# A change to a kernel

A Trainium2 kernel in raw Bass. Each change is traced through the code before it is run; then its result is given, and at the end why.

## The inputs

The reference program's inputs, by name, type and shape:

~~~text
L0_attn_a_up_x: float32 [8, 256, 128]
L0_attn_a_W_up: float32 [128, 256]
L0_attn_a_b_up: float32 [256]
L0_attn_a_conv_w: float32 [128, 3]
L0_attn_a_conv_b: float32 [128]
L0_attn_a_W_delta: float32 [128, 128]
L0_attn_a_b_delta: float32 [128]
L0_attn_a_W_B: float32 [128, 64]
L0_attn_a_b_B: float32 [64]
L0_attn_a_W_C: float32 [128, 64]
L0_attn_a_b_C: float32 [64]
L0_attn_a_A_log: float32 [128, 64]
L0_attn_a_D_skip: float32 [128]
L0_attn_a_W_down: float32 [128, 128]
L0_attn_a_b_down: float32 [128]
L0_attn_b_Wq: float32 [128, 128]
L0_attn_b_Wk: float32 [128, 128]
L0_attn_b_Wv: float32 [128, 128]
L0_attn_b_Wo: float32 [128, 128]
L0_attn_b_bo: float32 [128]
L0_ffn_Wqkv: float32 [6, 128, 3072]
L0_ffn_q_scale: float32 [6, 64]
L0_ffn_k_scale: float32 [6, 64]
L0_ffn_Wo: float32 [6, 1024, 128]
L0_ffn_ln_g: float32 [6, 128]
L0_ffn_ln_b: float32 [6, 128]
L0_ffn_W1: float32 [6, 128, 682]
L0_ffn_b1: float32 [6, 682]
L0_ffn_W2: float32 [6, 341, 128]
L0_ffn_b2: float32 [6, 128]
L1_attn_a_beta: float32 [16]
L1_attn_a_Wq: float32 [128, 128]
L1_attn_a_bq: float32 [128]
L1_attn_a_Wk: float32 [128, 128]
L1_attn_a_bk: float32 [128]
L1_attn_a_Wv: float32 [128, 128]
L1_attn_a_bv: float32 [128]
L1_attn_a_Wo: float32 [128, 128]
L1_attn_a_bo: float32 [128]
L1_attn_b_Wq: float32 [128, 128]
L1_attn_b_Wk: float32 [128, 128]
L1_attn_b_Wv: float32 [128, 128]
L1_attn_b_Wo: float32 [128, 128]
L1_attn_b_bo: float32 [128]
L1_ffn_w_gate: float32 [352, 128]
L1_ffn_w_up: float32 [352, 128]
L1_ffn_w_down: float32 [128, 352]
~~~

## The kernel

This version passes the check below. Parts that the changes do not touch are left out, as marked.

~~~python
from contextlib import ExitStack
import numpy as np
import concourse.bass as bass
from concourse import mybir
F32 = mybir.dt.float32
BF16 = mybir.dt.bfloat16
U32 = mybir.dt.uint32
ACT = mybir.ActivationFunctionType
ALU = mybir.AluOpType
AX = mybir.AxisListType
P = 128
B, L, C = 8, 256, 128
T = B * L
TT = T // P
BANK = 512
LN_EPS = 1e-5
def view(ap, dims, off=0):
    return bass.AP(ap.tensor, ap.offset + off, [list(ap.ap[0])] + [list(d) for d in dims])
def need(eng, sem, value):
    if isinstance(value, int) and value <= 0:
        return
    eng.wait_ge(sem, value)
class Mem:
    def __init__(self, nc, tag):
        self.nc, self.tag, self.ctx = nc, tag, ExitStack()
    def __enter__(self):
        self.ctx.__enter__()
        return self
    def __exit__(self, *a):
        return self.ctx.__exit__(*a)
    def sb(self, name, shape, dt=F32):
        return self.ctx.enter_context(self.nc.sbuf_tensor(f"{self.tag}_{name}", shape, dt))
    def ps(self, name, shape, dt=F32):
        return self.ctx.enter_context(self.nc.psum_tensor(f"{self.tag}_{name}", shape, dt))
    def block(self):
        return self.ctx.enter_context(self.nc.Block())
class Net:
    def __init__(self, nc, dram, out, root):
        self.nc, self.d, self.out, self.root = nc, dram, out, root
        self.xT = root.sb("xT", [P, B, L])
        self.zT = root.sb("zT", [P, B, L])
        self.ident = root.sb("ident", [P, P])
        self.identb = root.sb("identb", [P, P], BF16)
# ... lines 44 to 49 stand in the diff
        self.past = []
    def sem(self, name):
        self.in_use.append(self.nc.alloc_semaphore(name))
        return self.in_use[-1]
    def next_sublayer(self):
        self.past, self.in_use = self.in_use, []
    def release_past(self):
        for sem in self.past:
            self.nc.release_semaphore(sem)
        self.past = []
def load_stream(net):
    nc = net.nc
    with Mem(nc, "load") as m:
        xtok = m.sb("xtok", [P, TT, C])
        ptr = [m.ps(f"ptr{i}", [P, BANK]) for i in range(4)]
        x_in, ident_ok, turned, const_ok = (net.sem(f"load_{n}") for n in ("x_in", "ident_ok", "turned", "const_ok"))
        block = m.block()
        @block.sync
        def _(sp):
            sp.dma_start(xtok[:, :, :], net.d["x"].rearrange("b (h p) c -> p (b h) c", p=P)).then_inc(x_in, 16)
        @block.gpsimd
        def _(pool):
            nc.gpsimd.memset(net.ident[:, :], 0.0).then_inc(const_ok, 1)
            nc.gpsimd.memset(net.mean[:, :], 1.0 / C)
            nc.gpsimd.memset(net.ones[:, :], 1.0)
            pool.wait_ge(const_ok, 1)
            nc.gpsimd.affine_select(out=net.ident[:, :], in_=net.ident[:, :], compare_op=ALU.not_equal, fill=1.0,
                                    base=0, pattern=[[-1, P]], channel_multiplier=1).then_inc(ident_ok, 1)
        @block.tensor
        def _(pe):
            pe.wait_ge(ident_ok, 1)
            pe.wait_ge(x_in, 16)
            for t in range(TT):
                ins = nc.tensor.transpose(ptr[t // 4][:, t % 4 * P:(t % 4 + 1) * P], xtok[:, t, :], net.ident[:, :])
                if t % 4 == 3:
                    ins.then_inc(turned, 1)
        @block.scalar
        def _(act):
            act.wait_ge(ident_ok, 1)
            nc.scalar.activation(net.identb[:, :], net.ident[:, :], ACT.Copy)
        @block.vector
# ... lines 91 to 96 stand in the diff
def store_stream(net):
    nc = net.nc
    with Mem(nc, "store") as m:
        xtok = m.sb("xtok", [P, TT, C])
        ptr = [m.ps(f"ptr{i}", [P, BANK]) for i in range(4)]
        turned, copied, stored = (net.sem(f"store_{n}") for n in ("turned", "copied", "stored"))
        out_v = net.out.rearrange("b (h p) c -> p (b h) c", p=P)
        block = m.block()
        @block.tensor
        def _(pe):
            for t in range(TT):
                ins = nc.tensor.transpose(ptr[t // 4][:, t % 4 * P:(t % 4 + 1) * P],
                                          net.xT[:, t // 2, t % 2 * P:(t % 2 + 1) * P], net.ident[:, :])
                if t % 4 == 3:
                    ins.then_inc(turned, 1)
        @block.vector
        def _(dve):
            for q in range(4):
                dve.wait_ge(turned, q + 1)
                nc.vector.tensor_copy(xtok[:, 4 * q:4 * q + 4, :].rearrange("p t c -> p (t c)"), ptr[q][:, :]).then_inc(copied, 1)
        @block.sync
        def _(sp):
            for q in range(4):
                sp.wait_ge(copied, q + 1)
                sp.dma_start(out_v[:, 4 * q:4 * q + 4, :], xtok[:, 4 * q:4 * q + 4, :]).then_inc(stored, 16)
            sp.wait_ge(stored, 64)
SEED = float(0x5F3759DF)
ROOT_STEPS = 10
def inverse_root(nc, dve, sem, done, x, y, t):
    nc.vector.tensor_scalar(y[0].bitcast(U32), x.bitcast(U32), -0.5, SEED, ALU.mult, ALU.add).then_inc(sem, 1)
    for i in range(3):
        old, new = y[i % 2], y[(i + 1) % 2]
        dve.wait_ge(sem, done + 3 * i + 1)
        nc.vector.scalar_tensor_tensor(t[0], old, -0.5, old, ALU.mult, ALU.mult).then_inc(sem, 1)
        dve.wait_ge(sem, done + 3 * i + 2)
        nc.vector.tensor_tensor(t[1], t[0], x, ALU.mult).then_inc(sem, 1)
        dve.wait_ge(sem, done + 3 * i + 3)
        nc.vector.scalar_tensor_tensor(new, t[1], 1.5, old, ALU.add, ALU.mult).then_inc(sem, 1)
def pool_root_step(nc, step, x, y, t):
    if step == 0:
        return nc.gpsimd.tensor_scalar(y[0].bitcast(U32), x.bitcast(U32), -0.5, SEED, ALU.mult, ALU.add)
    i, part = divmod(step - 1, 4)
    old, new = y[i % 2], y[(i + 1) % 2]
    if part == 0:
        return nc.gpsimd.tensor_tensor(t[0], old, old, ALU.mult)
    if part == 1:
        return nc.gpsimd.tensor_tensor(t[1], t[0], x, ALU.mult)
# ... lines 144 to 217 stand in the diff
    for c in chunks:
        act.wait_ge(s["mag_ready"], c + 1)
        nc.scalar.activation(part("ex", c), part("mag", c), ACT.Exp, scale=-1.0).then_inc(s["ex_ready"], 1)
def softplus_ln(nc, act, s, t, chunks):
    part = lambda n, c: t[n][:, c * BANK:(c + 1) * BANK]
    for c in chunks:
        act.wait_ge(s["w1_ready"], c + 1)
        nc.scalar.activation(part("lnw", c), part("w", c), ACT.Ln).then_inc(s["lnw_ready"], 1)
def softplus_dve(nc, dve, s, t, chunks, out):
    part = lambda n, c: t[n][:, c * BANK:(c + 1) * BANK]
    for c in chunks:
        dve.wait_ge(s["pre_ready"], c + 1)
        nc.vector.scalar_tensor_tensor(part("mag", c), part("pre", c), -1.0, part("pre", c), ALU.mult, ALU.max).then_inc(s["mag_ready"], 1)
    for c in chunks:
        dve.wait_ge(s["ex_ready"], c + 1)
        nc.vector.tensor_scalar(part("w", c), part("ex", c), 1.0, None, ALU.add).then_inc(s["w1_ready"], 1)
        dve.wait_ge(s["w1_ready"], c + 1)
        nc.vector.scalar_tensor_tensor(part("err", c), part("w", c), -1.0, part("ex", c), ALU.add, ALU.subtract).then_inc(s["err_ready"], 1)
    for c in chunks:
        dve.wait_ge(s["lnw_ready"], c + 1)
        dve.wait_ge(s["err_ready"], c + 1)
        nc.vector.tensor_tensor(part("tail", c), part("lnw", c), part("err", c), ALU.subtract).then_inc(s["tail_ready"], 1)
        dve.wait_ge(s["tail_ready"], c + 1)
        nc.vector.scalar_tensor_tensor(out(c), part("pre", c), 0.0, part("tail", c), ALU.max, ALU.add).then_inc(s["sp_ready"], 1)
DI, NS, TAPS = 128, 64, 3
NQ = T // BANK
SEQ_Q = BANK // L
def mamba(net, tag):
    nc, d = net.nc, net.d
    p_ = "L0_attn_a_"
    with Mem(nc, tag) as m:
# ... lines 249 to 256 left out
        parts = [m.sb(f"parts{i}", [3 * 32, 2, T], BF16) for i in range(2)]
        pick = m.sb("pick", [3 * 32, 32], BF16)
# ... lines 259 to 263 left out
        w_in, cols_in = net.sem(f"{tag}_w_in"), net.sem(f"{tag}_cols_in")
# ... lines 265 to 275 left out
        with Mem(nc, f"{tag}_in") as mi:
# ... lines 277 to 281 left out
            rest = [mi.sb(f"rest{i}", [P, T]) for i in range(3)]
            low = [mi.sb(f"low{i}", [P, T], BF16) for i in range(3)]
            sp_ = {n: mi.sb(f"sp_{n}", [P, T]) for n in ("pre", "mag", "ex", "w", "err", "lnw", "tail")}
            p_left, p_right, p_delta, p_bc = ([mi.ps(f"p_{n}{i}", [P, BANK]) for i in range(2)] for n in ("left", "right", "delta", "bc"))
            names = ("pad_ok up_ready left_ready right_ready conv0 conv1 conv2 x_ready delta_up pre_ready "
                     "bc_up bc_ready low_ready rest_ready parts_in a_ready mag_ready ex_ready w1_ready err_ready lnw_ready tail_ready sp_ready").split()
            s = {n: net.sem(f"{tag}_{n}") for n in names}
# ... lines 289 to 305 left out
            def _(pe):
# ... lines 307 to 312 left out
                def down(q):
# ... lines 314 to 317 left out
                    nc.tensor.matmul(p_bc[q % 2][:, :], w_bc[:, :], chunk(x, q), start=True, stop=True).then_inc(s["bc_up"], 1)
# ... lines 319 to 327 left out
            def _(act):
# ... lines 329 to 342 left out
                for q in range(NQ):
                    act.wait_ge(s["bc_up"], q + 1)
                    nc.scalar.activation(rest[0][:, q * BANK:(q + 1) * BANK], p_bc[q % 2][:, :], ACT.Identity, bias=cols[:, 4:5]).then_inc(s["bc_ready"], 1)
                    nc.scalar.activation(part(sp_["pre"], q), p_delta[q % 2][:, :], ACT.Identity, bias=cols[:, 3:4]).then_inc(s["pre_ready"], 1)
                for k in range(3):
# ... lines 348 to 350 left out
                    nc.scalar.activation(low[k][:, :], rest[k][:, :], ACT.Copy).then_inc(s["low_ready"], 1)
# ... lines 352 to 354 left out
            def _(dve):
# ... lines 356 to 358 left out
                for k in range(3):
                    nc.vector.tensor_copy(pick[32 * k:32 * k + 32, :], net.identb[0:32, 0:32])
                for q in range(NQ):
                    dve.wait_ge(s["left_ready"], q + 1)
                    tap = lambda k: left[:, SEQ_Q * q:SEQ_Q * (q + 1), k:k + L]
                    pair = lambda t: t[:, q % 2, :].rearrange("p (b l) -> p b l", b=SEQ_Q)
                    need(dve, s["x_ready"], q - 1)
                    nc.vector.tensor_scalar(pair(c0), tap(2), cols[:, 7:8], cols[:, 2:3], ALU.mult, ALU.add).then_inc(s["conv0"], 1)
                    dve.wait_ge(s["conv0"], q + 1)
                    nc.vector.scalar_tensor_tensor(pair(c1), tap(1), cols[:, 6:7], pair(c0), ALU.mult, ALU.add).then_inc(s["conv1"], 1)
                    dve.wait_ge(s["conv1"], q + 1)
                    nc.vector.scalar_tensor_tensor(pair(c2), tap(0), cols[:, 5:6], pair(c1), ALU.mult, ALU.add).then_inc(s["conv2"], 1)
# ... lines 371 to 377 left out
        with Mem(nc, f"{tag}_scan") as ms:
# ... lines 379 to 391 left out
            decay = [ms.ps(f"decay{i}", [P, BANK]) for i in range(2)]
            p_b = [ms.ps(f"p_b{i}", [P, BANK]) for i in range(2)]
            p_c = [ms.ps(f"p_c{i}", [P, BANK]) for i in range(2)]
            p_y = [ms.ps(f"p_y{i}", [P, BANK]) for i in range(CH)]
            names = "first_ok b_spread c_spread b_ready c_ready decayed driven scanned hc_dve hc_pool summed y_ready gate_ready down_ready".split()
            s = {n: net.sem(f"{tag}_scan_{n}") for n in names}
# ... lines 398 to 418 left out
            def _(pe):
                def spread_b(g):
# ... lines 421 to 424 left out
                    nc.tensor.matmul(p_b[g % 2][:, :], view(pick[:, n % 32:n % 32 + 1], [[0, P]]), parts[0][:, n // 32, q * BANK:(q + 1) * BANK],
                                     start=True, stop=True).then_inc(s["b_spread"], 1)
                def spread_c(g):
# ... lines 428 to 434 left out
                    nc.tensor.matmul(p_c[g % 2][:, :], view(pick[:, n % 32:n % 32 + 1], [[0, P]]), parts[1][:, n // 32, q * BANK:(q + 1) * BANK],
                                     start=True, stop=True).then_inc(s["c_spread"], 1)
                def add_y(g):
# ... lines 438 to 441 left out
                    nc.tensor.matmul(p_y[g % CH][:, :], net.ident[:, :], hc[:, g % RING, :], start=c < CH, stop=c >= ALL - CH,
                                     skip_group_check=True).then_inc(s["summed"], 1)
# ... lines 444 to 457 left out
            def _(act):
                act.wait_ge(s["first_ok"], 1)
                tail = lambda t, q: chunk(t, q).rearrange("p (b l) -> p b l", b=SEQ_Q)[:, :, 1:]
                def copy_b(g):
# ... lines 462 to 465 left out
                    nc.scalar.activation(b_all[:, g % AHEAD, :], p_b[g % 2][:, :], ACT.Copy).then_inc(s["b_ready"], 1)
                def decays(g):
# ... lines 468 to 470 left out
                    nc.scalar.activation(decay[g % 2][:, :].rearrange("p (b l) -> p b l", b=SEQ_Q)[:, :, 1:], tail(delta, columns(g)), ACT.Exp,
                                         scale=a_neg[:, state(g):state(g) + 1]).then_inc(s["decayed"], 1)
                def copy_c(g):
                    act.wait_ge(s["c_spread"], g + 1)
                    need(act, s["hc_pool"], pool_count(g) - 2)
                    nc.scalar.activation(c_all[:, pool_count(g) % 2, :], p_c[g % 2][:, :], ACT.Copy).then_inc(s["c_ready"], 1)
# ... lines 477 to 485 left out
            def _(pool):
# ... lines 487 to 492 left out
                def times_c(g):
                    pool.wait_ge(s["c_ready"], pool_count(g))
                    pool.wait_ge(s["scanned"], g + 1)
                    if g >= RING:
                        pool.wait_ge(s["summed"], sums_through[g - RING])
# ... lines 498 to 503 left out
            def _(dve):
# ... lines 505 to 507 left out
                def scan(g):
# ... lines 509 to 513 left out
                    nc.vector.tensor_tensor_scan(h[:, g % RING, :], decay[g % 2][:, :], drive[:, g % AHEAD, :], 0.0,
                                                 ALU.mult, ALU.add).then_inc(s["scanned"], 1)
                def times_c(g):
                    dve.wait_ge(s["scanned"], g + 1)
                    dve.wait_ge(s["c_spread"], g + 1)
                    if g >= RING:
                        dve.wait_ge(s["summed"], sums_through[g - RING])
                    nc.vector.tensor_tensor(hc[:, g % RING, :], h[:, g % RING, :], p_c[g % 2][:, :], ALU.mult).then_inc(s["hc_dve"], 1)
                def finish(half):
                    for j in range(CH):
                        q = CH * half + j
                        dve.wait_ge(s["summed"], sums_through[ALL * (half + 1) - CH + j])
                        need(dve, s["gate_ready"], q - 1)
                        nc.vector.scalar_tensor_tensor(y[:, q % 2, :], chunk(x, q), d_skip[:, :], p_y[j][:, :], ALU.mult, ALU.add).then_inc(s["y_ready"], 1)
# ... lines 528 to 536 left out
                for q in range(NQ):
                    dve.wait_ge(s["down_ready"], q + 1)
                    nc.vector.scalar_tensor_tensor(chunk(net.xT, q), (p_b[q % 2] if q < 2 else p_c[q % 2])[:, :], b_down[:, :], chunk(net.xT, q),
                                                   ALU.add, ALU.add)
# ... lines 541 to 543 left out
WIN = 32
# ... lines 545 to 548 left out
QB = 64
KW = QB + WIN
PAIRS = HEADS // 2
COUPLES = 4
NU = 2 * COUPLES
PR_RING = 6
# ... lines 555 to 569 left out
def local_transformer(net, tag):
    nc, d = net.nc, net.d
    with Mem(nc, tag) as m:
# ... lines 573 to 582 left out
        s = {n: net.sem(f"{tag}_{n}") for n in "wqkv_in0 wqkv_in1 wo_in w1_in w2_in cols_in const_in".split()}
        WPARTS = 6
        def load_wqkv(sp, k, part):
            own = slice(part * BANK, (part + 1) * BANK)
# ... lines 587 to 617 left out
        sq = m.sb("sq", [P, 2, BANK])
# ... lines 619 to 637 left out
        var = m.sb("var", [P, 2])
        newton = m.sb("newton", [P, 2, 2, 7])
        diag = m.sb("diag", [P, 2, P])
        xn = m.sb("xn", [P, L])
        g = m.sb("g", [P, 3, L])
        pj = [m.ps(f"pj{i}", [P, BANK]) for i in range(2)]
        fb = m.ps("fb", [P, BANK])
        tb = [[m.ps(f"tb{i}{j}", [P, BANK]) for j in range(2)] for i in range(2)]
        ob = m.ps("ob", [P, BANK])
        names = ("consts rope_ok pad_ok xs_ready projected squared summed_sq rotated summed v_projected v_ready v_moved0 v_moved1 "
                 "root_steps scaled var_in probs_turned probs_copied qk_turned qk_copied scored maxed exped weighted "
                 "pv_ready sum_inv o_copied wo_ready z1_ready xs2_ready centred squared2 var_ready std_steps diag_ready spread "
                 "xn0_ready xn_ready up_ready gelu_ready g_ready down_ready z_ready").split()
        s.update({n: net.sem(f"{tag}_{n}") for n in names})
# ... lines 652 to 663 left out
        def before(ring, step, seq, banks):
            at = next(i for i, e in enumerate(ring) if (e[0], e[2]) == step)
            for i in range(at - banks, at - banks * len(ring), -banks):
                kind, lag, j = ring[i % len(ring)]
                other = seq + ring[at][1] - lag + i // len(ring)
# ... lines 669 to 718 left out
        def _(pool):
# ... lines 720 to 733 left out
            def scaled_rope(k):
                for which in range(2):
                    own = qkscale[:, k, which, :]
                    nc.gpsimd.tensor_tensor(rope[:, k, :, 2 * which, :], rope0[:, :, 2 * which, :],
                                            view(own, [[0, 2], [1, DH]]), ALU.mult)
                    nc.gpsimd.tensor_tensor(rope[:, k, :, 2 * which + 1, :].rearrange("p t (a c) -> p t a c", a=2),
                                            rope0[:, :, 2 * which + 1, :].rearrange("p t (a c) -> p t a c", a=2),
                                            view(own, [[0, 2], [-DH // 2, 2], [1, DH // 2]], DH // 2),
                                            ALU.mult).then_inc(s["rope_ok"], 1)
            def add_parts(a, par, u):
                pool.wait_ge(s["rotated"], QK_UNITS * a + u + 1)
                nc.gpsimd.tensor_tensor(qk[:, u, :], qk[:, u, :], rb[:, u % 2, :], ALU.add).then_inc(s["summed"], 1)
            def scale(a, par, u):
                pool.wait_ge(s["root_steps"], ROOT_ALL * a + ROOT_ALL)
                pool.wait_ge(s["summed"], QK_UNITS * a + u + 1)
                r = view(rinv[:, u * 8:(u + 1) * 8], [[1, 8], [0, DH]])
                nc.gpsimd.tensor_tensor(heads8(qk[:, u, :]), heads8(qk[:, u, :]), r, ALU.mult).then_inc(s["scaled"], 1)
            def root(a, par, step):
# ... lines 752 to 759 left out
            def norm_p(c, par, k):
                pool.wait_ge(s["sum_inv"], COUPLES * c + k // 2 + 1)
                at = pr[:, (NU * c + k) % PR_RING, :, WIN:WIN + KW]
                nc.gpsimd.tensor_tensor(at, at, view(rsum[:, k // 2, k % 2, 0:1], [[1, 4], [0, KW]]), ALU.mult).then_inc(s["weighted"], 1)
            def iteration(run):
                run(add_parts, 2, 6)
                run(root, 2, 0)
                run(root, 2, 1)
                run(root, 2, 2)
                run(root, 2, 3)
                run(root, 2, 4)
                run(add_parts, 2, 7)
                run(root, 2, 5)
                run(root, 2, 6)
                run(root, 2, 7)
                run(root, 2, 8)
                run(root, 2, 9)
                run(norm_p, 3, 0)
                run(norm_p, 3, 1)
                run(root, 2, 10)
                run(norm_p, 3, 2)
                run(root, 2, 11)
                run(norm_p, 3, 3)
                run(root, 2, 12)
                run(root, 2, 13)
                run(scale, 2, 0)
                run(scale, 2, 1)
# ... lines 787 to 809 left out
        def _(pe):
# ... lines 811 to 857 left out
            def turn_probs(c, par, kk):
                banks = free_pair("probs", c, kk)
                pe.wait_ge(s["weighted"], NU * c + 2 * kk + 2)
                for h in range(2):
                    for i in range(4):
                        for low in range(2):
                            rows, at = slice(low * QB, (low + 1) * QB), (4 * h + i) * QB
# ... lines 865 to 879 left out
            def turn_qk(b, par, j):
                banks = free_pair("qk", b, j)
                pe.wait_ge(s["scaled"], QK_UNITS * b + 2 * j + 2)
                for half in range(2):
                    for i in range(4):
                        for low in range(2):
                            rows, at = slice(low * QB, (low + 1) * QB), (4 * half + i) * QB
# ... lines 887 to 897 left out
            def centre(e, par, _):
                pe.wait_ge(s["xs2_ready"], 2 * e + 2)
                pe.wait_ge(s["z1_ready"], e + 1)
                nc.tensor.matmul(fb[:, 0:L], net.center[:, :], xs2[:, :], start=True, stop=True).then_inc(s["centred"], 1)
            def variance(e, par, _):
                pe.wait_ge(s["squared2"], e + 1)
                for t in range(2):
                    ins = nc.tensor.matmul(fb[:, L + t:L + t + 1], sq2[:, t * P:(t + 1) * P], net.mean[:, :], start=True, stop=True)
                ins.then_inc(s["var_ready"], 1)
            def spread(e, par, _):
# ... lines 908 to 910 left out
                ins.then_inc(s["spread"], 1)
# ... lines 912 to 969 left out
        def _(act):
            def square(a, par, u):
                act.wait_ge(s["projected"], QK_UNITS * a + u + 1)
                need(act, s["summed_sq"], QK_UNITS * a + u - 1)
                nc.scalar.activation(sq[:, u % 2, :], projection_bank("rotated", u)[:, :], ACT.Square).then_inc(s["squared"], 1)
            def copy_v(b, par, j):
# ... lines 976 to 980 left out
                nc.scalar.activation(v[:, par, j // 2, j % 2 * 8:(j % 2 + 1) * 8, :], heads8(projection_bank("v_ready", j)[:, :]),
                                     ACT.Copy).then_inc(s["v_ready"], 1)
# ... lines 983 to 991 left out
            def copy_probs(c, par, j):
# ... lines 993 to 995 left out
                nc.scalar.activation(prT[:, kk % PT_RING, low, :], pair_of_banks("probs", kk)[low][:, :], ACT.Copy).then_inc(s["probs_copied"], 1)
            def copy_qk(b, par, i):
# ... lines 998 to 1003 left out
                nc.scalar.activation((qT, kT)[which][:, par, :, first:first + QB],
                                     pair_of_banks("qk", j)[low][:, :].rearrange("p (a t) -> p a t", t=QB), ACT.Copy).then_inc(s["qk_copied"], 1)
            def square2(e, par, _):
                act.wait_ge(s["centred"], e + 1)
                nc.scalar.activation(sq2[:, :], fb[:, 0:L], ACT.Square)
                nc.scalar.activation(cen[:, :], fb[:, 0:L], ACT.Copy).then_inc(s["squared2"], 1)
# ... lines 1010 to 1074 left out
        def _(dve):
            z = net.zT
            def shift_in(n, par, _):
# ... lines 1078 to 1081 left out
                for own, to, count in ((slice(0, h), 0, L), (slice(h, C), 1, L - 1)):
                    nc.vector.tensor_reduce(xs[own, par, to:to + count], z[own, n % B, 0:count].rearrange("p (t o) -> p t o", o=1),
                                            AX.X, ALU.add).then_inc(s["xs_ready"], 1)
            def rotate(a, par, u):
                t, which, dep = u // 4, u // 2 % 2, a // B
                bank = projection_bank("rotated", u)
                dve.wait_ge(s["squared"], QK_UNITS * a + u + 1)
# ... lines 1089 to 1099 left out
            def sum_squares(a, par, u):
                dve.wait_ge(s["squared"], QK_UNITS * a + u + 1)
                if u == 0:
                    need(dve, s["root_steps"], ROOT_ALL * (a - 2) + 1)
                nc.vector.tensor_reduce(ss[:, par, 8 * u:8 * u + 8], heads8(sq[:, u % 2, :]), AX.X, ALU.add).then_inc(s["summed_sq"], 1)
            def maxima(c, par, k):
                dve.wait_ge(s["scored"], COUPLES * c + k // 2 + 1)
                scores = pair_of_banks("score", k // 2)[k % 2]
                nc.vector.tensor_reduce(nmax[:, k, :], scores[:, 0:4 * KW].rearrange("p (i k) -> p i k", i=4),
                                        AX.X, ALU.max, negate=True).then_inc(s["maxed"], 1)
# ... lines 1110 to 1122 left out
            def residual1(e, par, _):
# ... lines 1124 to 1126 left out
                for own, to, count in ((slice(0, h), 0, L), (slice(h, C), 1, L - 1)):
                    nc.vector.tensor_tensor(xs2[own, to:to + count], z[own, e % B, 0:count], fb[own, 0:count], ALU.add).then_inc(s["xs2_ready"], 1)
                need(dve, s["z_ready"], B + e - 1)
                nc.vector.tensor_tensor(z1[:, e % 2, :], z[:, e % B, :], fb[:, 0:L], ALU.add).then_inc(s["z1_ready"], 1)
            def add_eps(e, par, _):
# ... lines 1132 to 1134 left out
                nc.vector.tensor_scalar(newton[:, :, :, 3], view(fb[:, L:L + 2], [[0, 2], [1, 2]]), LN_EPS, -0.5,
                                        ALU.add, ALU.mult).then_inc(s["var_in"], 1)
# ... lines 1137 to 1152 left out
            def affine(e, par, _):
                if e == 0:
                    dve.wait_ge(s["cols_in"], 16 * 9)
                dve.wait_ge(s["spread"], e + 1)
                nc.vector.scalar_tensor_tensor(fb[:, L:2 * L], fb[:, 0:L], cols[:, e // B, 7:8], cen[:, :], ALU.mult, ALU.mult).then_inc(s["xn0_ready"], 1)
            def gate(e, par, j):
                dve.wait_ge(s["gelu_ready"], 3 * e + 3)
                dve.wait_ge(s["up_ready"], 3 * e + (2 if j == 0 else 3))
                at = L if j != 1 else 0
                nc.vector.scalar_tensor_tensor(g[0:FT[j], j, :], fb[0:FT[j], at:at + L], cols[0:FT[j], e // B, j:j + 1], g[0:FT[j], j, :],
                                               ALU.add, ALU.mult).then_inc(s["g_ready"], 1)
            def residual2(f, par, _):
                dve.wait_ge(s["down_ready"], f + 1)
                dve.wait_ge(s["z1_ready"], f + 1)
                nc.vector.scalar_tensor_tensor(z[:, f % B, :], fb[:, 0:L], cols[:, f // B, 6:7], z1[:, f % 2, :],
                                               ALU.add, ALU.add).then_inc(s["z_ready"], 1)
# ... lines 1169 to 1230 left out
NH, HD = 16, 8
SLO = NH
SHI = L // SLO
def turn_weights(nc, pe, w_in, bank, ident, sem):
    for i in range(w_in.shape[1]):
        ins = nc.tensor.transpose(bank[:, i * C:(i + 1) * C], w_in[:, i, :], ident[:, :])
    ins.then_inc(sem, 1)
def dense_attention(net, tag):
    nc, d = net.nc, net.d
    p_ = "L0_attn_b_"
    EE = NH * NH
    PR = EE * HD
    A_DVE = 13
    with Mem(nc, tag) as m:
# ... lines 1245 to 1247 left out
        w_in_ok, bo_in = net.sem(f"{tag}_w_in"), net.sem(f"{tag}_bo_in")
# ... lines 1249 to 1264 left out
        bank = [m.ps(f"bank{i}", [P, BANK]) for i in range(8)]
# ... lines 1266 to 1269 left out
        s = {n: net.sem(f"{tag}_{n}") for n in names}
        block = m.block()
        @block.tensor
        def _(pe):
# ... lines 1274 to 1282 left out
            def sum_products(t):
# ... lines 1284 to 1289 left out
                ins.then_inc(s["summed"], 1)
# ... lines 1291 to 1298 left out
            for a in range(NH):
                ins = nc.tensor.transpose(bank[a // 4][:, a % 4 * P:(a % 4 + 1) * P], o_all[:, a, :, :].rearrange("p s c -> p (s c)"), net.ident[:, :])
                if a % 4 == 3:
                    ins.then_inc(s["turned"], 1)
# ... lines 1303 to 1307 left out
        def _(act):
            act.wait_ge(s["w_turned"], 1)
            nc.scalar.activation(wT[:, :, :].rearrange("p i c -> p (i c)"), bank[7][:, :], ACT.Copy).then_inc(s["w_ready"], 1)
            def copy(t):
                act.wait_ge(s["projected"], t + 1)
                need(act, s["prod_dve"], t - 3)
                nc.scalar.activation(qkv[:, t, :], bank[t % 4][:, 0:3 * C], ACT.Copy).then_inc(s["qkv_ready"], 1)
            def exps(t):
# ... lines 1316 to 1318 left out
                nc.scalar.activation(pr[:, t % 2, :], sh[:, t % 2, :], ACT.Exp, scale=float(HD) ** -0.5).then_inc(s["exped"], 1)
# ... lines 1320 to 1325 left out
            for q in range(4):
                act.wait_ge(s["turned"], q + 1)
                nc.scalar.activation(yT[:, :, 4 * q:4 * q + 4, :], view(bank[q][:, 0:1], [[SHI, B], [P, 4], [1, SHI]]), ACT.Copy).then_inc(s["yT_ready"], 1)
# ... lines 1329 to 1334 left out
        def _(pool):
            def part(t):
                pool.wait_ge(s["qkv_ready"], t + 1)
                need(pool, s["summed"], t - 1)
                products(nc.gpsimd, t, A_DVE, NH, qkv[:, t, 0:1]).then_inc(s["prod_pool"], 1)
            def weigh(t):
# ... lines 1341 to 1344 left out
                nc.gpsimd.tensor_tensor(view(pv[:, t % 2, 0:1], [[PR // NH, NH], [NH, HD], [1, NH]]), p, v, ALU.mult).then_inc(s["weighed"], 1)
# ... lines 1346 to 1352 left out
        def _(dve):
# ... lines 1354 to 1358 left out
            def maxima(t):
                dve.wait_ge(s["summed"], t + 1)
                rows = e[t % 2][:, 0:EE].rearrange("p (a b) -> p a b", a=NH)
                need(dve, s["shifted"], t - 1)
                nc.vector.tensor_reduce(mx[:, t % 2, :], rows, AX.X, ALU.max).then_inc(s["maxed"], 1)
# ... lines 1364 to 1367 left out
            def sum_probs(t):
                dve.wait_ge(s["exped"], t + 1)
                nc.vector.tensor_reduce(sums[:, t % 2, :], pr[:, t % 2, :].rearrange("p (a b) -> p a b", a=NH), AX.X, ALU.add).then_inc(s["psummed"], 1)
# ... lines 1371 to 1374 left out
            def sum_values(t):
                dve.wait_ge(s["weighed"], t + 1)
                need(dve, s["o_ready"], t - 1)
                nc.vector.tensor_reduce(o[:, t % 2 * P:(t % 2 + 1) * P], pv[:, t % 2, :].rearrange("p (o b) -> p o b", b=NH), AX.X, ALU.add).then_inc(s["u_ready"], 1)
            def divide(t):
                dve.wait_ge(s["inverted"], t + 1)
                dve.wait_ge(s["u_ready"], t + 1)
                nc.vector.tensor_tensor(o_all[:, :, t, :], o[:, t % 2 * P:(t % 2 + 1) * P].rearrange("p (a c) -> p a c", c=HD),
                                        view(inv[:, t % 2, 0:1], [[1, NH], [0, HD]]), ALU.mult).then_inc(s["o_ready"], 1)
# ... lines 1384 to 1401 left out
def linear_attention(net, tag):
# ... lines 1403 to 1408 left out
    with Mem(nc, tag) as m:
# ... lines 1410 to 1412 left out
        w_in_ok, cols_in = net.sem(f"{tag}_w_in"), net.sem(f"{tag}_cols_in")
# ... lines 1414 to 1425 left out
        scale = m.sb("scale", [P, 1])
# ... lines 1427 to 1437 left out
        bank = [m.ps(f"bank{i}", [P, BANK]) for i in range(8)]
        names = ("w_turned w_ready heads_ok blocks_ok grown scaled shrunk projected v_ready mag_ready ex_ready w1_ready err_ready lnw_ready "
                 "tail_ready sp_ready summed_k qks_ready prod_ready spread av_ready num_ready den_up den_ready o_ready out_ready pre_ready").split()
        s = {n: net.sem(f"{tag}_{n}") for n in names}
        flat = lambda t: t.rearrange("p b l -> p (b l)")
        part = lambda t, c: t[:, c * BANK:(c + 1) * BANK]
# ... lines 1444 to 1446 left out
        def _(pe):
# ... lines 1448 to 1455 left out
            def spread(u):
# ... lines 1457 to 1459 left out
                nc.tensor.matmul(bank[4 + u % 2][:, 0:nr * L], blocks[:, :], prod[:, u % 2, 0:nr, :].rearrange("p r l -> p (r l)"),
                                 start=True, stop=True).then_inc(s["spread"], 1)
# ... lines 1462 to 1492 left out
        def _(act):
# ... lines 1494 to 1496 left out
            nc.scalar.activation(wT[:, :, :].rearrange("p i c -> p (i c)"), bank[7][:, :], ACT.Copy).then_inc(s["w_ready"], 1)
            def argument(c):
                act.wait_ge(s["projected"], c + 1)
                nc.scalar.activation(part(sp_["pre"], c), bank[c % 8][:, :], ACT.Identity, bias=shrunk_bias[:, c // NQ:c // NQ + 1],
                                     scale=shrink[:, :]).then_inc(s["pre_ready"], 1)
# ... lines 1502 to 1512 left out
        def _(pool):
            q, k = qk[:, 0, :, :], qk[:, 1, :, :]
            for u, (step, r0, nr) in enumerate(UNITS_L):
# ... lines 1516 to 1521 left out
                if u == 1:
                    for j in range(1, B):
                        pool.wait_ge(s["summed_k"], j)
                        nc.gpsimd.tensor_tensor(ksum[:, j, :], ksum[:, j - 1, :], k[:, j, :], ALU.add).then_inc(s["summed_k"], 1)
# ... lines 1526 to 1530 left out
        def _(dve):
            nc.vector.tensor_reduce(of_head[:, :], net.ident[:, :].rearrange("p (a c) -> p a c", c=HD), AX.X, ALU.add).then_inc(s["heads_ok"], 1)
            dve.wait_ge(s["heads_ok"], 1)
            nc.vector.tensor_copy(blocks[:, :].rearrange("p (a c) -> p a c", c=HD), view(of_head[:, 0:1], [[1, NH], [0, HD]])).then_inc(s["blocks_ok"], 1)
            dve.wait_ge(s["grown"], 1)
            nc.vector.tensor_scalar(scale[:, :], grow[:, :], float(HD) ** 0.5, None, ALU.mult).then_inc(s["scaled"], 1)
            dve.wait_ge(s["scaled"], 1)
            nc.vector.reciprocal(shrink[:, :], scale[:, :]).then_inc(s["shrunk"], 1)
# ... lines 1539 to 1543 left out
            def weigh(u):
                step, r0, nr = UNITS_L[u]
                dve.wait_ge(s["spread"], u + 1)
# ... lines 1547 to 1582 left out
def fp4_sems(net, tag, name):
    return {n: net.sem(f"{tag}_{name}_{n}") for n in ("am", "scale", "inv0", "inv", "a", "expo", "magic", "moved", "q", "out")}
# ... lines 1585 to 1588 left out
def fp4_max(nc, t, s, src):
    nc.vector.tensor_reduce(t["am"][:, :], in_blocks(src), AX.X, ALU.max, apply_absolute_value=True).then_inc(s["am"], 1)
def fp4_scale(nc, dve, t, s, count, src, free):
    need(dve, s["out"], free)
    dve.wait_ge(s["am"], count)
    nc.vector.tensor_scalar(t["scale"][:, :], t["am"][:, :], 1.0 / 6.0, 1e-12, ALU.mult, ALU.max).then_inc(s["scale"], 1)
    dve.wait_ge(s["scale"], count)
    nc.vector.reciprocal(t["inv0"][:, :], t["scale"][:, :]).then_inc(s["inv0"], 1)
    dve.wait_ge(s["inv0"], count)
    nc.vector.tensor_scalar(t["inv"][:, :], t["inv0"][:, :], TIES_DOWN, None, ALU.mult).then_inc(s["inv"], 1)
    dve.wait_ge(s["inv"], count)
    nc.vector.tensor_tensor(in_blocks(t["a"][:, :]), in_blocks(src), per_block(t["inv"][:, :]), ALU.mult).then_inc(s["a"], 1)
    dve.wait_ge(s["a"], count)
    nc.vector.tensor_scalar(t["expo"][:, :].bitcast(U32), t["a"][:, :].bitcast(U32), EXPONENT, None, ALU.bitwise_and).then_inc(s["expo"], 1)
    dve.wait_ge(s["expo"], count)
    nc.vector.tensor_scalar(t["magic"][:, :], t["expo"][:, :], 1.0, MAGIC, ALU.max, ALU.mult).then_inc(s["magic"], 1)
def fp4_round(eng, ops, t, s, count):
    eng.wait_ge(s["magic"], count)
    ops.tensor_tensor(t["moved"][:, :], t["a"][:, :], t["magic"][:, :], ALU.add).then_inc(s["moved"], 1)
    eng.wait_ge(s["moved"], count)
    ops.tensor_tensor(t["q"][:, :], t["moved"][:, :], t["magic"][:, :], ALU.subtract).then_inc(s["q"], 1)
def fp4_times_scale(eng, ops, t, s, count, out):
    eng.wait_ge(s["q"], count)
    ops.tensor_tensor(in_blocks(out), in_blocks(t["q"][:, :]), per_block(t["scale"][:, :]), ALU.mult).then_inc(s["out"], 1)
def fp4_weights(net, tag):
    nc, d = net.nc, net.d
    with Mem(nc, f"{tag}_w") as m:
# ... lines 1616 to 1620 left out
        pad_ok, w_in, turned = (net.sem(f"{tag}_w_{n}") for n in ("pad_ok", "w_in", "turned"))
        def prefetch(sp):
            for j, rows in enumerate(DF_TILES):
                for i, name in enumerate(("L1_ffn_w_gate", "L1_ffn_w_up")):
                    sp.dma_start(raw[0:rows, (2 * j + i) * C:(2 * j + i + 1) * C], d[name][j * P:j * P + rows, :]).then_inc(w_in, 16)
            sp.dma_start(raw[:, WIDE:], d["L1_ffn_w_down"]).then_inc(w_in, 16)
        normalise(net, tag, prefetch)
        bank = [m.ps(f"bank{i}", [P, BANK]) for i in range(3)]
# ... lines 1629 to 1641 left out
        def _(pe):
# ... lines 1643 to 1648 left out
            ins.then_inc(turned, 1)
        @block.scalar
        def _(act):
            act.wait_ge(turned, 1)
# ... lines 1653 to 1656 left out
def fp4_ffn(net, tag):
# ... lines 1658 to 1663 left out
    with Mem(nc, tag) as m:
# ... lines 1665 to 1679 left out
        s = {n: net.sem(f"{tag}_{n}") for n in names}
# ... lines 1681 to 1739 left out
        def _(act):
            def fetch(n):
                need(act, s["z_turned"], n)
                nc.scalar.activation(zn[:, :], net.zT[:, bass.ds(n % B, 1), :].rearrange("p a l -> p (a l)"), ACT.Copy).then_inc(s["zn_ready"], 1)
            def copy_x(n, par):
                act.wait_ge(s["xq_turned"], n + 1)
                need(act, s["up_ready"], 2 * (n - 1))
                nc.scalar.activation(xqT[:, par, :], p_x[:, L:2 * L], ACT.Copy).then_inc(s["xqT_ready"], 1)
# ... lines 1748 to 1751 left out
            def copy_h(r):
# ... lines 1753 to 1755 left out
                nc.scalar.activation(hqT[0:DF_TILES[2], 2, :], p_h[0:DF_TILES[2], 1, 0:L], ACT.Copy).then_inc(s["hqT_ready"], 1)
# ... lines 1757 to 1840 left out
        bank = [m.ps(f"bank{i}", [P, BANK]) for i in range(8)]
# ... lines 1842 to 1941 left out
            nc.vector.tensor_reduce(sums[:, :], ex[:, :, :], AX.X, ALU.add).then_inc(s["summed"], 1)
# ... lines 1943 to 1958 left out
        net = Net(nc, dram, out, root)
# ... lines 1960 to 1966 left out
def shape_constants():
# ... lines 1968 to 1975 left out
    scale = np.power(base[None, :], power[:, None]).astype(f32)
# ... lines 1977 to 1997 left out
~~~

## The check

Each version is built for the chip and then run in the instruction-level simulator with its race detector on. The run must end, and the outputs must be finite and agree with the reference within bounds. A version can fail by a data race, a semaphore race, a deadlock, NaN or inf, wrong values, a read of memory that it has not written, or a refusal by the build. The simulator fills memory that was never written with NaN and refuses most reads of bytes that still belong to an earlier tile.

## Change 1, to the kernel above

~~~diff
--- before.py
+++ after.py
@@ -44,6 +44,7 @@
         self.center = root.sb("center", [P, P])
         self.mean = root.sb("mean", [P, 1])
         self.ones = root.sb("ones", [P, P])
+        self.pick = root.sb("pick", [P, BANK // P, P])
         self.w_gate_up = root.sb("w_gate_up", [P, 2, 352])
         self.w_down4 = root.sb("w_down4", [P, 3, C])
         self.in_use = []
@@ -91,6 +92,8 @@
         def _(dve):
             dve.wait_ge(ident_ok, 1)
             nc.vector.tensor_scalar(net.center[:, :], net.ident[:, :], 1.0 / C, None, ALU.subtract)
+            for j in range(BANK // P):
+                nc.vector.tensor_reduce(net.pick[:, j, :], view(net.ident[:, :], [[0, P], [P * P // BANK, BANK // P]], j), AX.X, ALU.add)
             for q in range(4):
                 dve.wait_ge(turned, q + 1)
                 nc.vector.tensor_copy(net.xT[:, 2 * q:2 * q + 2, :].rearrange("p b l -> p (b l)"), ptr[q][:, :])
@@ -144,74 +147,83 @@
     if part == 2:
         return nc.gpsimd.tensor_scalar(t[0], t[1], -0.5, 1.5, ALU.mult, ALU.add)
     return nc.gpsimd.tensor_tensor(new, t[0], old, ALU.mult)
+def warm(nc, net, bank, count):
+    for _ in range(count):
+        nc.tensor.matmul(bank, net.identb[:, :], view(net.identb[:, :], [[0, BANK // P], [1, P]]), start=True, stop=True)
 def normalise(net, tag, prefetch):
     nc = net.nc
     with Mem(nc, f"{tag}_ln") as m:
         NT = BANK // P
         NC = T // BANK
+        GAP = P // NC
         sq = m.sb("sq", [P, T])
-        var = m.sb("var", [P, TT])
-        root = [m.sb(f"root{i}", [P, TT]) for i in range(2)]
-        tmp = [m.sb(f"tmp{i}", [P, TT]) for i in range(2)]
-        diag = m.sb("diag", [P, T])
-        p_cen = [m.ps(f"p_cen{i}", [P, BANK]) for i in range(NC)]
-        p_bc = [m.ps(f"p_bc{i}", [P, BANK]) for i in range(NC)]
-        p_var = p_bc[NC - 1]
-        centred, squared, copied, summed, roots, diag_dve, diag_act, spread = (
-            net.sem(f"{tag}_ln_{n}") for n in ("centred", "squared", "copied", "summed", "roots", "diag_dve", "diag_act", "spread"))
+        var = m.sb("var", [P, NC, NT])
+        root = [m.sb(f"root{i}", [P, P]) for i in range(2)]
+        tmp = [m.sb(f"tmp{i}", [P, NC, NT]) for i in range(2)]
+        rootT = m.sb("rootT", [P, P])
+        p_cen = m.ps("p_cen", [P, NC, BANK])
+        p_bc = m.ps("p_bc", [P, NC, BANK])
+        p_var, p_rootT, p_idle = p_bc[:, NC - 1, 0:P], p_bc[:, NC - 2, 0:P], p_bc[:, 0, :]
+        cleared, centred, squared, summed, roots, turned, copied, spread = (
+            net.sem(f"{tag}_ln_{n}") for n in ("cleared", "centred", "squared", "summed", "roots", "turned", "copied", "spread"))
         x = net.xT[:, :, :].rearrange("p b l -> p (b l)")
         z = net.zT[:, :, :].rearrange("p b l -> p (b l)")
         part = lambda t, q: t[:, q * BANK:(q + 1) * BANK]
+        by_tile = lambda t: t.rearrange("p (q c) -> p q c", c=GAP)[:, :, 0:NT]
         block = m.block()
         @block.sync
         def _(sp):
             prefetch(sp)
         @block.gpsimd
         def _(pool):
+            for r in root:
+                nc.gpsimd.memset(r[:, :], 0.0).then_inc(cleared, 1)
             for sem in net.past:
                 pool.sem_clear(sem)
         @block.tensor
         def _(pe):
+            def centre(q):
+                nc.tensor.matmul(p_cen[:, q, :], net.center[:, :], part(x, q), start=True, stop=True).then_inc(centred, 1)
+            def variance(q):
+                pe.wait_ge(squared, q + 1)
+                for j in range(NT):
+                    t, at = NT * q + j, GAP * q + j
+                    ins = nc.tensor.matmul(p_var[:, at:at + 1], sq[:, t * P:(t + 1) * P], net.mean[:, :], start=True, stop=True)
+                return ins
+            centre(0)
+            centre(1)
             for q in range(NC):
-                nc.tensor.matmul(p_cen[q][:, :], net.center[:, :], part(x, q), start=True, stop=True).then_inc(centred, 1)
-            for t in range(TT):
-                if t % NT == 0:
-                    pe.wait_ge(squared, t // NT + 1)
-                ins = nc.tensor.matmul(p_var[:, t:t + 1], sq[:, t * P:(t + 1) * P], net.mean[:, :], start=True, stop=True)
+                if q + 2 < NC:
+                    centre(q + 2)
+                ins = variance(q)
             ins.then_inc(summed, 1)
-            for q in range(NC):
-                if q < NC // 2:
-                    pe.wait_ge(diag_dve, q + 1)
-                else:
-                    pe.wait_ge(diag_act, q - NC // 2 + 1)
-                nc.tensor.matmul(p_bc[q][:, :], net.ones[:, :], part(diag, q), start=True, stop=True).then_inc(spread, 1)
+            warm(nc, net, p_idle, 8)
+            pe.wait_ge(roots, 1 + ROOT_STEPS)
+            nc.tensor.transpose(p_rootT, root[1][:, :], net.ident[:, :]).then_inc(turned, 1)
+            pe.wait_ge(copied, 1)
+            for j in range(NT):
+                for q in range(NC):
+                    rows = slice(GAP * q, GAP * (q + 1))
+                    ins = nc.tensor.matmul(p_bc[:, q, j * P:(j + 1) * P], net.pick[rows, j, :], rootT[rows, :], start=True, stop=True)
+                ins.then_inc(spread, 1)
         @block.scalar
         def _(act):
             for q in range(NC):
                 act.wait_ge(centred, q + 1)
-                nc.scalar.activation(part(sq, q), p_cen[q][:, :], ACT.Square).then_inc(squared, 1)
-            act.wait_ge(roots, 1 + ROOT_STEPS)
-            for t in range(TT // 2, TT):
-                ins = nc.scalar.activation(diag[:, t * P:(t + 1) * P], net.ident[:, :], ACT.Copy, scale=root[1][:, t:t + 1])
-                if t % NT == NT - 1:
-                    ins.then_inc(diag_act, 1)
+                nc.scalar.activation(part(sq, q), p_cen[:, q, :], ACT.Square).then_inc(squared, 1)
+            act.wait_ge(turned, 1)
+            nc.scalar.activation(rootT[:, :], p_rootT, ACT.Copy).then_inc(copied, 1)
         @block.vector
         def _(dve):
-            for q in range(NC):
-                dve.wait_ge(squared, q + 1)
-                nc.vector.tensor_copy(part(z, q), p_cen[q][:, :]).then_inc(copied, 1)
             dve.wait_ge(summed, 1)
-            nc.vector.tensor_scalar(var[:, :], p_var[:, 0:TT], LN_EPS, None, ALU.add).then_inc(roots, 1)
+            nc.vector.tensor_scalar(var[:, :, :], by_tile(p_var), LN_EPS, None, ALU.add).then_inc(roots, 1)
+            dve.wait_ge(cleared, 2)
             dve.wait_ge(roots, 1)
-            inverse_root(nc, dve, roots, 1, var[:, :], [r[:, :] for r in root], [t[:, :] for t in tmp])
-            dve.wait_ge(roots, 1 + ROOT_STEPS)
-            for q in range(NC // 2):
-                nc.vector.tensor_tensor(part(diag, q).rearrange("p (t c) -> p t c", c=P), view(net.ident[:, :], [[0, NT], [1, P]]),
-                                        view(root[1][:, q * NT:q * NT + 1], [[1, NT], [0, P]]), ALU.mult).then_inc(diag_dve, 1)
-            for q in range(NC):
-                dve.wait_ge(spread, q + 1)
-                dve.wait_ge(copied, q + 1)
-                nc.vector.tensor_tensor(part(z, q), part(z, q), p_bc[q][:, :], ALU.mult)
+            inverse_root(nc, dve, roots, 1, var[:, :, :], [by_tile(r[:, :]) for r in root], [t[:, :, :] for t in tmp])
+            by_bank = lambda t, j: t[:, :, j * P:(j + 1) * P]
+            for j in range(NT):
+                dve.wait_ge(spread, j + 1)
+                nc.vector.tensor_tensor(z.rearrange("p (q c) -> p q c", q=NC)[:, :, j * P:(j + 1) * P], by_bank(p_cen, j), by_bank(p_bc, j), ALU.mult)
     net.release_past()
 def softplus_exp(nc, act, s, t, chunks):
     part = lambda n, c: t[n][:, c * BANK:(c + 1) * BANK]
~~~

### Trace

1. Hunks in order.
 - `Net.__init__`: adds `pick`, [128, 4, 128] F32 in SBUF (2 KiB per partition).
 - `load_stream`, DVE: four `tensor_reduce` fill `pick` from `ident`.
 - `warm`: PE matmuls of `identb` into a given bank.
 - `normalise` buffers: `root` becomes [128, 128], `var` and `tmp` become [128, 4, 4], `diag` goes and `rootT` comes. `p_cen` and `p_bc` become one four-bank tensor each. Semaphores `cleared` and `turned` are new, `diag_dve` and `diag_act` go, `copied` changes meaning.
 - Pool: two memsets of `root`.
 - PE: centres run ahead, variances go to columns 32q+j, then warm-up, one transpose and 16 small matmuls.
 - ACT: squares, then one copy to `rootT`.
 - DVE: the copy of `p_cen` to `z` goes; root on strided views; four final products straight from PSUM.

2. `pick`. The view has dims [[0, 128], [32, 4]] at offset j, so `pick[p, j, m]` sums `ident[p, j]`, `ident[p, j+32]`, `ident[p, j+64]`, `ident[p, j+96]`. For j = 0 it is 1 at p = 0, 32, 64, 96; for j = 3 at 3, 35, 67, 99. The last index read is 3+96 = 99, inside the 128 columns. Is `ident` complete? `dve.wait_ge(ident_ok, 1)` stands above. `pick` is read by PE only in the later block of `normalise`, where `center`, written by the same engine in the same place, is read too. The output shape [128, 128] fits [128, 128, 4] reduced over X.

3. Space. `root` grows from 64 to 512 bytes each and `rootT` adds 512, while `diag` drops 8192, so this scope shrinks. In PSUM, 4 + 4 banks of 2 KiB are 16 KiB, the same eight banks as the removed lists. `pick` adds 2 KiB to every later scope, whose totals cannot be formed from the printed lines.

4. Centres and variances. PE issues centre(0), centre(1); at q = 0 centre(2) and variance(0), which waits `squared` 1; at q = 1 centre(3) and variance(1); q = 2 and q = 3 only variances. ACT waits `centred` q+1, and the centres are issued in order 0 to 3, so counts 1 to 4 name the right banks. Can ACT's wait and PE's wait lock? variance(0) needs only square 0, which needs centre(0), already issued. ACT reads `p_cen` bank q while PE writes a later `p_cen` bank or `p_bc` bank 3: different banks. The sixteen variance columns in bank 3 are 0–3, 32–35, 64–67, 96–99. Each has `start=True`, which by the Trainium skill's PSUM page clears bits and not data, so earlier columns keep their values.

5. Root. `by_tile(p_var)` reads exactly those sixteen columns after `summed` 1. `var` increments `roots` to 1; DVE then waits `cleared` 2, so the Pool memsets precede its writes into `root`. `inverse_root` starts with done = 1: first write to 2, then nine steps, ending at 11. PE waits `1 + ROOT_STEPS` = 11. The final `new` is y[1], y[0], y[1] over three iterations, hence `root[1]`, the one transposed. Could the transpose read unwritten columns? The other 112 columns are zero from `memset`, and `cleared` is ordered before `roots` 11 through DVE. No NaN enters.

6. Warm-up. Eight matmuls write `p_bc` bank 0 from `identb`, 4×128 = 512 columns. Meanwhile DVE reads bank 3 for `var`. The banks differ, nobody reads bank 0 before the spread overwrites it, and `identb` was written by ACT in `load_stream`. Nothing collides here.

7. Transpose and copy. `p_rootT` is bank 2. ACT waits `turned` 1 and increments `copied`; PE waits `copied` 1 before it writes bank 2 again. Then `rootT[32q+j, n]` is the inverse root of token n in tile 4q+j.

8. Spread arithmetic. For j = 0, q = 1: rows 32–63, `pick` is 1 only at row 32, so bank 1 columns 0–127 get the roots of tile 4. For j = 3, q = 3: row 99, tile 15, bank 3 columns 384–511. Values are right. Do different row tiles share a bank? Row group 32q always writes bank q, so each bank has one row tile here.

9. Spread against its reader. PE runs j outermost and q inside, with `ins.then_inc(spread, 1)` after q = 3, and no wait between one j and the next. DVE does `dve.wait_ge(spread, j + 1)` and reads `by_bank(p_bc, j)`, columns j*128 to j*128+127 of all four banks. At j = 0: `spread` is 1, DVE reads columns 0–127 of banks 0–3; PE, waiting on nothing, issues j = 1, q = 0 into bank 0 columns 128–255, then banks 1, 2 and 3. Does anything hold PE back? The last PE wait is `pe.wait_ge(copied, 1)`, above the loop; DVE's product increments nothing. At j = 2 the same holds against j = 3; only the last product has no matmul after it. In the removed code each `spread` count released a whole bank that PE did not touch again; now each bank is written four times.
 The bytes are disjoint, so does that save it? The Trainium skill's PSUM page says that a TensorE write and a VectorE read on one bank and quadrant collide even at disjoint columns, and that guarding must be by bank and not by address. All 128 partitions are in play, so every quadrant is shared. The conflict follows.

10. The same product takes `by_bank(p_cen, j)` and `by_bank(p_bc, j)`, both in PSUM. The removed lines had copied `p_cen` into `z` in SBUF first. The Trainium skill's PSUM page allows a VectorE instruction one tensor input from PSUM: the second reads as zeros, with no error reported. On the chip `z` would come out zero. Whether the builder refuses this, or the simulator models it, does not follow from the printed lines.

11. Remaining. `cleared` has two increments from Pool and one waiter at 2; the clears of `net.past` touch the previous sublayer's semaphores only. Nothing further turns up.

12. Weighing. Two faults stand in the final products. The unordered PE writes and DVE reads of the same `p_bc` banks hold on every schedule, since no semaphore goes from these DVE reads back to PE. The two PSUM inputs are a rule violation that could be a build refusal or zeros in `z`. The bank conflict is expected to be reported first, with refusal by the build as the main alternative.

Verdict before the run: it fails with a data race (chance of passing: 10 in 100).

### Result

The version was refused by the build.

~~~text
AssertionError: tensor_tensor: in0 and in1 cannot both be in PSUM; an instruction reads at most one non-scalar input from PSUM (copy one to SBUF first)
  line 1977, in program: run[name](net, name)
  line 287, in mamba: normalise(net, tag, prefetch)
  line 216, in normalise: @block.vector
  line 226, in _: nc.vector.tensor_tensor(z.rearrange("p (q c) -> p q c", q=NC)[:, :, j * P:(j + 1) * P], by_bank(p_cen, j), by_bank(p_bc, j), ALU.mult)
~~~

## Trying a fix

Step 10: line 226's in0 and in1 are `by_bank(p_cen, j)` and `by_bank(p_bc, j)`, both PSUM. The repair copies `p_cen` into `z`, counted by `moved`. For step 9's overlap, each `spread` count must release a finished bank, so the loops swap.

~~~diff
--- before.py
+++ after.py
@@ -165,6 +165,6 @@
         p_bc = m.ps("p_bc", [P, NC, BANK])
         p_var, p_rootT, p_idle = p_bc[:, NC - 1, 0:P], p_bc[:, NC - 2, 0:P], p_bc[:, 0, :]
-        cleared, centred, squared, summed, roots, turned, copied, spread = (
-            net.sem(f"{tag}_ln_{n}") for n in ("cleared", "centred", "squared", "summed", "roots", "turned", "copied", "spread"))
+        cleared, centred, squared, moved, summed, roots, turned, copied, spread = (
+            net.sem(f"{tag}_ln_{n}") for n in ("cleared", "centred", "squared", "moved", "summed", "roots", "turned", "copied", "spread"))
         x = net.xT[:, :, :].rearrange("p b l -> p (b l)")
         z = net.zT[:, :, :].rearrange("p b l -> p (b l)")
@@ -202,7 +202,7 @@
             nc.tensor.transpose(p_rootT, root[1][:, :], net.ident[:, :]).then_inc(turned, 1)
             pe.wait_ge(copied, 1)
-            for j in range(NT):
-                for q in range(NC):
-                    rows = slice(GAP * q, GAP * (q + 1))
+            for q in range(NC):
+                rows = slice(GAP * q, GAP * (q + 1))
+                for j in range(NT):
                     ins = nc.tensor.matmul(p_bc[:, q, j * P:(j + 1) * P], net.pick[rows, j, :], rootT[rows, :], start=True, stop=True)
                 ins.then_inc(spread, 1)
@@ -216,4 +216,7 @@
         @block.vector
         def _(dve):
+            for q in range(NC):
+                dve.wait_ge(squared, q + 1)
+                nc.vector.tensor_copy(part(z, q), p_cen[:, q, :]).then_inc(moved, 1)
             dve.wait_ge(summed, 1)
             nc.vector.tensor_scalar(var[:, :, :], by_tile(p_var), LN_EPS, None, ALU.add).then_inc(roots, 1)
@@ -221,8 +224,8 @@
             dve.wait_ge(roots, 1)
             inverse_root(nc, dve, roots, 1, var[:, :, :], [by_tile(r[:, :]) for r in root], [t[:, :, :] for t in tmp])
-            by_bank = lambda t, j: t[:, :, j * P:(j + 1) * P]
-            for j in range(NT):
-                dve.wait_ge(spread, j + 1)
-                nc.vector.tensor_tensor(z.rearrange("p (q c) -> p q c", q=NC)[:, :, j * P:(j + 1) * P], by_bank(p_cen, j), by_bank(p_bc, j), ALU.mult)
+            for q in range(NC):
+                dve.wait_ge(spread, q + 1)
+                dve.wait_ge(moved, q + 1)
+                nc.vector.tensor_tensor(part(z, q), part(z, q), p_bc[:, q, :], ALU.mult)
     net.release_past()
 def softplus_exp(nc, act, s, t, chunks):
~~~

Each product now takes one PSUM input. The copy of bank q waits for ACT's square of it, and `moved` orders copy before product. PE finishes all four column blocks of bank q before `spread` q + 1 and never returns to it. The 16 matmuls keep their values. No memory is added; one semaphore per normalisation is. Later build rules or space taken by `pick` remain the main risk, though the PE and ACT blocks were already built. Chance of passing: 85 in 100.

The patched version passed the check.

The pass confirms that one PSUM input per product builds and that the values agree. The patch cures the refusal; the loop swap was not tested alone, so the run does not prove step 9's conflict, and the patched version was not run on a chip. It gives up the direct read of `p_cen` and the interleaving of row groups across banks. The Scalar engine, which already reads `p_cen` for the squares, could make the copy instead.

## Why change 1 failed

The deciding rule is that an instruction reads at most one non-scalar input from PSUM. It comes from the build message; the Trainium skill's PSUM page states the same limit for VectorE. Before the change, `nc.vector.tensor_copy(part(z, q), p_cen[q][:, :])` put the centred values in SBUF, so the product had one PSUM input. The assertion fires while the program is traced, so no schedule is examined.

On a chip. The build refuses this version, so no program exists and nothing reaches a chip.

The trace in hindsight. Step 10 found the cause but left open whether the builder refuses the pair, and step 12 ranked it below the bank conflict. Step 10's reservation was fair: the rule it cites gives silent zeros on the chip, and that the builder refuses the pair is known only from the message. The false step is the ranking in step 12 and the verdict drawn from it: the check builds each version before it runs it, so a refusal of the pair, if the builder makes one, is reported before any race. The printed `ALU.mult` line and the two `m.ps` lines sufficed to find the pair.

Step 9's conflict stands by the code: `spread` reaches 1 while the matmuls of the next j, into the same four banks, wait on nothing that DVE does. No run shows it, since the failing version was never simulated. The patched version does not have it: the matmuls finish bank q before `spread` reaches q + 1, and DVE waits for that count.

The counts in steps 2 to 8 hold on recount.

To carry over. When a change feeds a PSUM bank straight into a two-input Vector instruction, for instance by removing a PSUM-to-SBUF copy, check the memory of both non-scalar inputs; if both are in PSUM, forecast the build refusal ahead of any race.
